# Pacing of the indirect row gathers on the GpSimd queue: a small scratch tile, a new semaphore and extra instructions in the gather loop

A Trainium2 kernel in raw Bass, reviewed for correctness before it was run.

## The reference

~~~python
import numpy as np
import jax
import jax.numpy as jnp
def _softmax(x, axis=-1):
    return jax.nn.softmax(x, axis=axis)
def _gelu(x):
    return jax.nn.gelu(x, approximate=True)
def _silu(x):
    return jax.nn.silu(x)
def _sigmoid(x):
    return jax.nn.sigmoid(x)
def _layernorm(x, axis=-1, eps=1e-05):
    m = jnp.mean(x, axis=axis, keepdims=True)
    v = jnp.var(x, axis=axis, keepdims=True)
    return (x - m) / jnp.sqrt(v + eps)
def _scatter_add(tgt, idx, src, axis=0):
    return tgt.at[idx].add(src)
def _segment_sum(src, seg, n):
    return jax.ops.segment_sum(src, seg, n)
kernel_name = 'mk_conv_preact_d2_conv_nchw1024_r2_9e8e17'
def setup_inputs(seed: int=0):
    np.random.seed(seed)
    _w = jnp.asarray
    def _rec_inputs():
        import jax
        import jax.numpy as jnp
        _gk = jax.random.key(seed)
        x = -0.0003929 + 0.9999 * jax.random.normal(jax.random.fold_in(_gk, 1), (16, 512, 32, 32), jnp.float32)
        return x
    x = _rec_inputs()
    def _L0_conv_setup():
        import jax, jax.numpy as jnp
        import numpy as np
        from jax import lax
        GROUPS = 8
        K = 3
        STRIDE = 1
        PAD = 1
        key = jax.random.key(seed)
        k1, k2, k3 = jax.random.split(key, 3)
        B, Cin, H, Wd = (16, 512, 32, 32)
        gin = Cin // GROUPS
        gout = 512 // GROUPS
        x = jax.random.normal(k1, (B, Cin, H, Wd), dtype=jnp.float32)
        W = jax.random.normal(k2, (GROUPS, gout, gin * K * K), dtype=jnp.float32) * 0.02
        b = jax.random.normal(k3, (GROUPS, gout), dtype=jnp.float32) * 0.02
        return {'x': x, 'W': W, 'b': b}
    _L0_conv_all = _L0_conv_setup()
    _L0_conv_in = {k: v for k, v in _L0_conv_all.items() if k in ('W', 'b')}
    del _L0_conv_all
    def _L1_conv_setup():
        import jax, jax.numpy as jnp
        import numpy as np
        EPS = 1e-05
        def _bn(x, g, b, m, v):
            s = (g / jnp.sqrt(v + EPS))[None, :, None, None]
            return (x - m[None, :, None, None]) * s + b[None, :, None, None]
        def _conv1x1(x, w, b):
            return jnp.einsum('bihw,oi->bohw', x, w) + b[None, :, None, None]
        def _conv3x3(x, w, b):
            y = jax.lax.conv_general_dilated(x, w, (1, 1), ((1, 1), (1, 1)), dimension_numbers=('NCHW', 'OIHW', 'NCHW'))
            return y + b[None, :, None, None]
        def _deform_conv3x3(x, offset, w, b):
            B, C, H, W = x.shape
            off = offset.reshape(B, 9, 2, H, W)
            dy, dx = (off[:, :, 0], off[:, :, 1])
            k = jnp.arange(9)
            ky = (k // 3 - 1).astype(x.dtype)
            kx = (k % 3 - 1).astype(x.dtype)
            hh = jnp.arange(H, dtype=x.dtype)
            ww = jnp.arange(W, dtype=x.dtype)
            py = hh[None, None, :, None] + ky[None, :, None, None] + dy
            px = ww[None, None, None, :] + kx[None, :, None, None] + dx
            y0 = jnp.floor(py)
            x0 = jnp.floor(px)
            ly = py - y0
            lx = px - x0
            y0i = y0.astype(jnp.int32)
            x0i = x0.astype(jnp.int32)
            xf = x.reshape(B, C, H * W)
            def gather(yi, xi):
                valid = (yi >= 0) & (yi < H) & (xi >= 0) & (xi < W)
                idx = jnp.clip(yi, 0, H - 1) * W + jnp.clip(xi, 0, W - 1)
                idx = idx.reshape(B, 1, -1)
                g = jnp.take_along_axis(xf, jnp.broadcast_to(idx, (B, C, idx.shape[-1])), axis=2)
                return g.reshape(B, C, 9, H, W) * valid[:, None].astype(x.dtype)
            v00 = gather(y0i, x0i)
            v01 = gather(y0i, x0i + 1)
            v10 = gather(y0i + 1, x0i)
            v11 = gather(y0i + 1, x0i + 1)
            wy1 = ly[:, None]
            wy0 = 1.0 - wy1
            wx1 = lx[:, None]
            wx0 = 1.0 - wx1
            val = v00 * wy0 * wx0 + v01 * wy0 * wx1 + v10 * wy1 * wx0 + v11 * wy1 * wx1
            Co = w.shape[0]
            return jnp.einsum('bckhw,ock->bohw', val, w.reshape(Co, C, 9)) + b[None, :, None, None]
        key = jax.random.key(seed)
        ks = jax.random.split(key, 24)
        B, Cin, H, W = (16, 512, 32, 32)
        C = 128
        f = jnp.float32
        d = {}
        d['x'] = jax.random.normal(ks[0], (B, Cin, H, W), f)
        d['conv1_w'] = jax.random.normal(ks[1], (C, Cin), f) * (1.0 / np.sqrt(Cin))
        d['conv1_b'] = jax.random.normal(ks[2], (C,), f) * 0.05
        d['bn1_g'] = jax.random.uniform(ks[3], (C,), f, 0.5, 1.5)
        d['bn1_b'] = jax.random.normal(ks[4], (C,), f) * 0.05
        d['bn1_m'] = jax.random.normal(ks[5], (C,), f) * 0.05
        d['bn1_v'] = jax.random.uniform(ks[6], (C,), f, 0.5, 1.5)
        d['off_w'] = jax.random.normal(ks[7], (18, C, 3, 3), f) * 0.01
        d['off_b'] = jax.random.normal(ks[8], (18,), f) * 0.01
        d['dconv_w'] = jax.random.normal(ks[9], (C, C, 3, 3), f) * (1.0 / np.sqrt(9 * C))
        d['dconv_b'] = jax.random.normal(ks[10], (C,), f) * 0.05
        d['bn2_g'] = jax.random.uniform(ks[11], (C,), f, 0.5, 1.5)
        d['bn2_b'] = jax.random.normal(ks[12], (C,), f) * 0.05
        d['bn2_m'] = jax.random.normal(ks[13], (C,), f) * 0.05
        d['bn2_v'] = jax.random.uniform(ks[14], (C,), f, 0.5, 1.5)
        d['conv2_w'] = jax.random.normal(ks[15], (4 * C, C), f) * (1.0 / np.sqrt(C))
        d['conv2_b'] = jax.random.normal(ks[16], (4 * C,), f) * 0.05
        d['bn3_g'] = jax.random.uniform(ks[17], (4 * C,), f, 0.5, 1.5)
        d['bn3_b'] = jax.random.normal(ks[18], (4 * C,), f) * 0.05
        d['bn3_m'] = jax.random.normal(ks[19], (4 * C,), f) * 0.05
        d['bn3_v'] = jax.random.uniform(ks[20], (4 * C,), f, 0.5, 1.5)
        return d
    _L1_conv_all = _L1_conv_setup()
    _L1_conv_in = {k: v for k, v in _L1_conv_all.items() if k in ('conv1_w', 'conv1_b', 'bn1_g', 'bn1_b', 'bn1_m', 'bn1_v', 'off_w', 'off_b', 'dconv_w', 'dconv_b', 'bn2_g', 'bn2_b', 'bn2_m', 'bn2_v', 'conv2_w', 'conv2_b', 'bn3_g', 'bn3_b', 'bn3_m', 'bn3_v')}
    del _L1_conv_all
    return {'x': x, 'L0_conv_W': _L0_conv_in['W'], 'L0_conv_b': _L0_conv_in['b'], 'L1_conv_conv1_w': _L1_conv_in['conv1_w'], 'L1_conv_conv1_b': _L1_conv_in['conv1_b'], 'L1_conv_bn1_g': _L1_conv_in['bn1_g'], 'L1_conv_bn1_b': _L1_conv_in['bn1_b'], 'L1_conv_bn1_m': _L1_conv_in['bn1_m'], 'L1_conv_bn1_v': _L1_conv_in['bn1_v'], 'L1_conv_off_w': _L1_conv_in['off_w'], 'L1_conv_off_b': _L1_conv_in['off_b'], 'L1_conv_dconv_w': _L1_conv_in['dconv_w'], 'L1_conv_dconv_b': _L1_conv_in['dconv_b'], 'L1_conv_bn2_g': _L1_conv_in['bn2_g'], 'L1_conv_bn2_b': _L1_conv_in['bn2_b'], 'L1_conv_bn2_m': _L1_conv_in['bn2_m'], 'L1_conv_bn2_v': _L1_conv_in['bn2_v'], 'L1_conv_conv2_w': _L1_conv_in['conv2_w'], 'L1_conv_conv2_b': _L1_conv_in['conv2_b'], 'L1_conv_bn3_g': _L1_conv_in['bn3_g'], 'L1_conv_bn3_b': _L1_conv_in['bn3_b'], 'L1_conv_bn3_m': _L1_conv_in['bn3_m'], 'L1_conv_bn3_v': _L1_conv_in['bn3_v']}
def reference(x, L0_conv_W, L0_conv_b, L1_conv_conv1_w, L1_conv_conv1_b, L1_conv_bn1_g, L1_conv_bn1_b, L1_conv_bn1_m, L1_conv_bn1_v, L1_conv_off_w, L1_conv_off_b, L1_conv_dconv_w, L1_conv_dconv_b, L1_conv_bn2_g, L1_conv_bn2_b, L1_conv_bn2_m, L1_conv_bn2_v, L1_conv_conv2_w, L1_conv_conv2_b, L1_conv_bn3_g, L1_conv_bn3_b, L1_conv_bn3_m, L1_conv_bn3_v):
    import jax
    import jax.numpy as jnp
    def _L0_conv_ref(x, W, b):
        import jax, jax.numpy as jnp
        import numpy as np
        from jax import lax
        GROUPS = 8
        K = 3
        STRIDE = 1
        PAD = 1
        B, Cin, H, Wd = x.shape
        G, gout, _ = W.shape
        gin = Cin // G
        kernel = W.reshape(G * gout, gin, K, K)
        out = lax.conv_general_dilated(x, kernel, window_strides=(STRIDE, STRIDE), padding=[(PAD, PAD), (PAD, PAD)], dimension_numbers=('NCHW', 'OIHW', 'NCHW'), feature_group_count=G)
        out = out + b.reshape(-1)[None, :, None, None]
        Ho = (H + 2 * PAD - K) // STRIDE + 1
        Wo = (Wd + 2 * PAD - K) // STRIDE + 1
        L = Ho * Wo
        out = out.reshape(B, G, gout, L).transpose(0, 1, 3, 2)
        out = out.reshape(B, G * gout, Ho, Wo)
        return out
    def _L1_conv_ref(x, conv1_w, conv1_b, bn1_g, bn1_b, bn1_m, bn1_v, off_w, off_b, dconv_w, dconv_b, bn2_g, bn2_b, bn2_m, bn2_v, conv2_w, conv2_b, bn3_g, bn3_b, bn3_m, bn3_v):
        import jax, jax.numpy as jnp
        import numpy as np
        EPS = 1e-05
        def _bn(x, g, b, m, v):
            s = (g / jnp.sqrt(v + EPS))[None, :, None, None]
            return (x - m[None, :, None, None]) * s + b[None, :, None, None]
        def _conv1x1(x, w, b):
            return jnp.einsum('bihw,oi->bohw', x, w) + b[None, :, None, None]
        def _conv3x3(x, w, b):
            y = jax.lax.conv_general_dilated(x, w, (1, 1), ((1, 1), (1, 1)), dimension_numbers=('NCHW', 'OIHW', 'NCHW'))
            return y + b[None, :, None, None]
        def _deform_conv3x3(x, offset, w, b):
            B, C, H, W = x.shape
            off = offset.reshape(B, 9, 2, H, W)
            dy, dx = (off[:, :, 0], off[:, :, 1])
            k = jnp.arange(9)
            ky = (k // 3 - 1).astype(x.dtype)
            kx = (k % 3 - 1).astype(x.dtype)
            hh = jnp.arange(H, dtype=x.dtype)
            ww = jnp.arange(W, dtype=x.dtype)
            py = hh[None, None, :, None] + ky[None, :, None, None] + dy
            px = ww[None, None, None, :] + kx[None, :, None, None] + dx
            y0 = jnp.floor(py)
            x0 = jnp.floor(px)
            ly = py - y0
            lx = px - x0
            y0i = y0.astype(jnp.int32)
            x0i = x0.astype(jnp.int32)
            xf = x.reshape(B, C, H * W)
            def gather(yi, xi):
                valid = (yi >= 0) & (yi < H) & (xi >= 0) & (xi < W)
                idx = jnp.clip(yi, 0, H - 1) * W + jnp.clip(xi, 0, W - 1)
                idx = idx.reshape(B, 1, -1)
                g = jnp.take_along_axis(xf, jnp.broadcast_to(idx, (B, C, idx.shape[-1])), axis=2)
                return g.reshape(B, C, 9, H, W) * valid[:, None].astype(x.dtype)
            v00 = gather(y0i, x0i)
            v01 = gather(y0i, x0i + 1)
            v10 = gather(y0i + 1, x0i)
            v11 = gather(y0i + 1, x0i + 1)
            wy1 = ly[:, None]
            wy0 = 1.0 - wy1
            wx1 = lx[:, None]
            wx0 = 1.0 - wx1
            val = v00 * wy0 * wx0 + v01 * wy0 * wx1 + v10 * wy1 * wx0 + v11 * wy1 * wx1
            Co = w.shape[0]
            return jnp.einsum('bckhw,ock->bohw', val, w.reshape(Co, C, 9)) + b[None, :, None, None]
        out = jax.nn.relu(_bn(_conv1x1(x, conv1_w, conv1_b), bn1_g, bn1_b, bn1_m, bn1_v))
        offset = _conv3x3(out, off_w, off_b)
        out = _deform_conv3x3(out, offset, dconv_w, dconv_b)
        out = _bn(out, bn2_g, bn2_b, bn2_m, bn2_v)
        out = _conv1x1(out, conv2_w, conv2_b)
        out = jax.nn.relu(_bn(out, bn3_g, bn3_b, bn3_m, bn3_v))
        return out
    def _gn(v, G=32, eps=1e-05):
        B_, C_, H_, W_ = v.shape
        g = v.reshape(B_, G, C_ // G, H_, W_)
        m = jnp.mean(g, axis=(2, 3, 4), keepdims=True)
        s = jnp.var(g, axis=(2, 3, 4), keepdims=True)
        return ((g - m) / jnp.sqrt(s + eps)).reshape(v.shape)
    def _ln_c(v, eps=1e-06):
        m = jnp.mean(v, axis=1, keepdims=True)
        s = jnp.var(v, axis=1, keepdims=True)
        return (v - m) / jnp.sqrt(s + eps)
    def _ln_t(v, eps=1e-05):
        m = jnp.mean(v, axis=-1, keepdims=True)
        s = jnp.var(v, axis=-1, keepdims=True)
        return (v - m) / jnp.sqrt(s + eps)
    def _to_tokens(v):
        B_, C_, H_, W_ = v.shape
        return v.reshape(B_, C_, H_ * W_).transpose(0, 2, 1)
    def _from_tokens(t, like):
        B_, C_, H_, W_ = like.shape
        return t.transpose(0, 2, 1).reshape(B_, C_, H_, W_)
    x = x + _L0_conv_ref(_gn(x), L0_conv_W, L0_conv_b)
    x = x + _L1_conv_ref(_gn(x), L1_conv_conv1_w, L1_conv_conv1_b, L1_conv_bn1_g, L1_conv_bn1_b, L1_conv_bn1_m, L1_conv_bn1_v, L1_conv_off_w, L1_conv_off_b, L1_conv_dconv_w, L1_conv_dconv_b, L1_conv_bn2_g, L1_conv_bn2_b, L1_conv_bn2_m, L1_conv_bn2_v, L1_conv_conv2_w, L1_conv_conv2_b, L1_conv_bn3_g, L1_conv_bn3_b, L1_conv_bn3_m, L1_conv_bn3_v)
    return x
_drawn_inputs = setup_inputs
def setup_inputs(seed=0):
    import zlib
    import numpy as np
    out = dict(_drawn_inputs(seed))
    spreads = {}
    factors = {'L0_conv_b': 3.177, 'L1_conv_off_b': 7.272}
    for name, (base, spread) in spreads.items():
        noise = np.random.default_rng([zlib.crc32(name.encode()), seed]).standard_normal(out[name].shape)
        drawn = base * np.exp(spread * noise) if base else spread * noise
        out[name] = jnp.asarray(drawn.astype(out[name].dtype))
    for name, factor in factors.items():
        out[name] = (out[name] * factor).astype(out[name].dtype)
    return out
~~~

## The kernel before

This version passed the check below.

Parts that the change does not touch are left out, as marked.

~~~python
import concourse.bass as bass
from concourse import mybir
from contextlib import ExitStack
def build_program(nc, x, w_group, b_group, w_in, w_off, b_off, w_def, w_out, bn, eye, fold, blocks, offset_fold,
                  grid, tables, out):
    f32, f16, i32, u32 = mybir.dt.float32, mybir.dt.float16, mybir.dt.int32, mybir.dt.uint32
    ALU = mybir.AluOpType
    ACT = mybir.ActivationFunctionType
    IMAGES, CHANNELS, HEIGHT, WIDTH = 16, 512, 32, 32
    PIX = HEIGHT * WIDTH
    HALF = PIX // 2
    HROWS = HEIGHT // 2
    QUADS = CHANNELS // 128
    GROUPS = 8
    GIN = CHANNELS // GROUPS
    TAPS = 9
    PITCH = WIDTH + 2
    PLANE = PITCH * (HEIGHT + 2)
    TILES = 9
    ROWS = TILES * 128
    HPLANE = PITCH * (HEIGHT + 3)
    NDX = ROWS + PITCH
    CH = 128
    OFFS = 2 * TAPS
    CHUNKS = 2 * TAPS
    SLOTS = CHUNKS
    SHIFT = 7
    RING = 3
    TBUFS = 3
    PER = 4
    ROW = 4 * CH
    COLS = PIX // GIN
    XBUFS = 4
    EPS = 1e-5
    ctx = ExitStack()
    with ctx:
        def sb(name, shape, dt):
            return ctx.enter_context(nc.sbuf_tensor("sb_" + name, shape, dt))
        def sem(name):
            return ctx.enter_context(nc.semaphore(name))
        xs = sb("xs", [128, XBUFS, QUADS, PIX], f32)
        split1 = sb("split1", [128, GROUPS, PLANE], f16)
        wg = sb("wg", [128, GROUPS, TAPS, 2 * GIN], f16)
        conv_sb = sb("conv_sb", [128, 3, PIX], f32)
        norm1 = sb("norm1", [128, PIX], f32)
        diff = sb("diff", [128, NDX + 2 * ROWS], f32)
        h_sb = sb("h_sb", [128, HPLANE], f32)
        h_split = sb("h_split", [128, 2, HPLANE], f16)
        table_sb = sb("table_sb", [128, TBUFS, ROW], f32)
        rows = sb("rows", [128, RING * PER, ROW], f32)
        val = sb("val", [128, 2, PER * CH], f32)
        valT = sb("valT", [128, 2, HALF], f32)
        w1 = sb("w1", [128, QUADS * CH], f32)
        w1_norm = sb("w1_norm", [128, QUADS * CH], f32)
        wo = sb("wo", [128, TAPS, 64], f16)
        wd = sb("wd", [128, TAPS * CH], f32)
        w2 = sb("w2", [128, QUADS * 128], f32)
        mid = sb("mid", [128, HALF], f32)
        res = sb("res", [128, QUADS, HALF], f32)
        eye_sb = sb("eye_sb", [128, 128], f32)
        blocks_sb = sb("blocks_sb", [128, 128], f32)
        fold_sb = sb("fold_sb", [128, GIN], f32)
        ofold_sb = sb("ofold_sb", [128, 2 * OFFS], f32)
        grid_sb = sb("grid_sb", [128, 8 * OFFS], f32)
        bias0 = sb("bias0", [128, GROUPS], f32)
        bias_off = sb("bias_off", [128, 1], f32)
        eps_sb = sb("eps_sb", [128, 1], f32)
        bn_sb = sb("bn_sb", [128, 6, 5], f32)
        bn_s = sb("bn_s", [128, 6], f32)
        bn_t = sb("bn_t", [128, 6], f32)
        bn_tmp = sb("bn_tmp", [128, 6], f32)
        raw2 = sb("raw2", [128, 2, 6], f32)
        sums1 = sb("sums1", [128, 2, QUADS], f32)
        mv2 = sb("mv2", [128, QUADS, 2], f32)
        gs1 = sb("gs1", [128, 6, QUADS], f32)
        gs2 = sb("gs2", [128, 6, QUADS], f32)
        h_bias = sb("h_bias", [128, 1], f32)
        pos = sb("pos", [128, 8 * OFFS], f32)
        posi = sb("posi", [128, 8 * OFFS], i32)
        posf = sb("posf", [128, 8 * OFFS], f32)
        posg = sb("posg", [128, 8 * OFFS], f32)
        frac = sb("frac", [128, 2, 8, TAPS, 2], f32)
        ridx = sb("ridx", [128, 2, 8, TAPS], i32)
        dx, dy, dxy = diff[:, 0:NDX], diff[:, NDX:NDX + ROWS], diff[:, NDX + ROWS:NDX + 2 * ROWS]
        offs_sb = w1_norm
        raw_wg = rows[:, :, :].rearrange("p a b -> p (a b)")[:, 0:GROUPS * TAPS * GIN]
        raw_wo = diff[:, 0:TAPS * OFFS]
        banks = [ctx.enter_context(nc.psum_tensor(f"bank{n}", [128, 512], f32)) for n in range(8)]
        pair_ps = banks[0:2]
        shuf_ps = banks[2]
        small_ps = banks[3]
        stat1_ps = small_ps[:, 0:2 * QUADS]
        stat2_ps = small_ps[:, 2 * QUADS:4 * QUADS]
        shift_ps = small_ps[:, 32:33]
        offT_ps = small_ps[:, 64:64 + 8 * OFFS]
        valT_ps = banks[4:6]
        def_ps = banks[6]
        out_ps = banks[7]
        weights_in = sem("weights_in")
        consts_in = sem("consts_in")
        pool_passed = sem("pool_passed")
        dve_passed = sem("dve_passed")
        zeroed = sem("zeroed")
        w_high = sem("w_high")
        w_rounded = sem("w_rounded")
        w_low = sem("w_low")
        bn_chain = sem("bn_chain")
        bn_sqrt = sem("bn_sqrt")
        x_loaded = [[sem(f"x_loaded{p}{q}") for q in range(QUADS)] for p in (0, 1)]
        sums_done = sem("sums_done")
        mean1_done = sem("mean1_done")
        read1_done = sem("read1_done")
        chain1 = sem("chain1")
        var1_done = sem("var1_done")
        root1_done = sem("root1_done")
        scale1_done = sem("scale1_done")
        norm1_done = sem("norm1_done")
        low1_done = sem("low1_done")
        stats2_done = sem("stats2_done")
        agg2_chain = sem("agg2_chain")
        mean2_done = sem("mean2_done")
        read2_done = sem("read2_done")
        square2 = sem("square2")
        recip2 = sem("recip2")
        var2_done = sem("var2_done")
        root2_done = sem("root2_done")
        scale2_done = sem("scale2_done")
        w1_done = sem("w1_done")
        shift_done = sem("shift_done")
        bias_done = sem("bias_done")
        conv_done = sem("conv_done")
        conv_out = sem("conv_out")
        shuf_done = sem("shuf_done")
        mid_done = sem("mid_done")
        in_done = sem("in_done")
        h_done = sem("h_done")
        h_high = sem("h_high")
        h_low = sem("h_low")
        diff_done = sem("diff_done")
        tile_done = sem("tile_done")
        tile_out = sem("tile_out")
        tile_stored = [sem(f"tile_stored{n}") for n in range(TBUFS)]
        off_done = sem("off_done")
        off_out = sem("off_out")
        offT_done = sem("offT_done")
        pos_chain = sem("pos_chain")
        pos_done = sem("pos_done")
        gathered = [[sem(f"gathered{n}_{i}") for i in range(PER)] for n in range(RING)]
        lerp_y = sem("lerp_y")
        val_done = sem("val_done")
        valT_done = sem("valT_done")
        val_out = sem("val_out")
        def_done = sem("def_done")
        d_out = sem("d_out")
        out_done = sem("out_done")
        relu_done = sem("relu_done")
        sum_done = sem("sum_done")
        stored = [sem(f"stored{n}") for n in range(QUADS)]
        N_CONSTS = 12
        POOL_GROUPS = 5
        def count(per, image, n):
            total = image * per + n
            return max(total, 0) if isinstance(image, int) else total
        def landed(image, c):
            return count(16 * CHUNKS // RING, image, 16 * (c // RING + 1))
        def run(eng, step):
            for t in (-2, -1, 0, 1):
                step(t, t % XBUFS, t >= 1, t >= 0, t >= -1, True)
            with eng.Fori(0, (IMAGES - 4) // XBUFS) as j:
                for k in range(2, 2 + XBUFS):
                    step(XBUFS * j + k, k % XBUFS, True, True, True, True)
            step(IMAGES - 2, (IMAGES - 2) % XBUFS, True, True, True, False)
            step(IMAGES - 1, (IMAGES - 1) % XBUFS, True, True, False, False)
            step(IMAGES, IMAGES % XBUFS, True, False, False, False)
        CONV_FIRST = {3: (3, 1), 4: (4, 0), 5: (4, 1), 6: (5, 0), 7: (5, 1), 8: (6, 1), 9: (7, 0),
                      12: (0, 1), 13: (1, 1)}
        CONV_THEN = {2: (3, 0), 7: (6, 0), 9: (7, 1), 11: (0, 0), 12: (1, 0), 16: (2, 0), 17: (2, 1)}
        NEXT_CONV = 11
        OUT_LATE = (6, 9)
        SHUFFLE = {5: (1, 0), 6: (1, 1), 8: (2, 0), 9: (2, 1), 10: (3, 0), 11: (3, 1), 15: (0, 0), 16: (0, 1)}
        NEXT_SHUFFLE = 12
        STATS = {2: 0, 7: 1, 10: 2, 12: 3}
        PARTS2 = (slice(0, 3), slice(3, 4))
        MEAN2, VAR2, ROOT2, SCALE2 = (11, 13), (11, 13), (11, 13), (12, 14)
        W1 = {13: (0, 1, 2), 14: (3,)}
        IN_CONV = {14: (0, 1), 15: (2, 3)}
        SHIFT_SLOT = 15
        H_SLOT = 16
        OFFSET = {17: 0, 0: 1, 1: 2, 2: 3}
        TABLE = {0: (1, 3), 1: (1, 3), 2: (0, 1, 3), 3: (1, 3)}
        TRANSPOSE_OFFSETS, COORDINATES = 3, 4
        SUMS = {0: 0, 2: 1, 4: 2, 5: 3}
        MEAN1, VAR1, ROOT1, SCALE1 = 6, 8, 8, 9
        APPLY = {9: 0, 11: 1, 13: 2, 15: 3}
        def tile_at(s, place):
            if place not in TABLE.get(s, ()):
                return None
            return sum(len(TABLE[r]) for r in TABLE if r < s) + TABLE[s].index(place)
        def plane(ap, row, col, nrows):
            v = ap[:, row * PITCH:(row + nrows) * PITCH]
            return v.rearrange("p (r c) -> p r c", c=PITCH)[:, :, col:col + WIDTH]
        def chunk_at(s, lag, t, tail, b):
            v = s - SHIFT - lag
            if v >= 0:
                return (t, 0, v) if b else (None, 0, 0)
            return (t - 1, 1, v + CHUNKS) if tail and v + CHUNKS >= 0 else (None, 0, 0)
        def outputs_at(s, lag, t, tail, b):
            for q in range(QUADS):
                image, back, c = chunk_at(s, lag + q, t, tail, b)
                if image is not None and c % TAPS == TAPS - 1:
                    yield image, back, c // TAPS, q
        block = ctx.enter_context(nc.Block())
        @block.sync
        def _(sp):
            def load_constants():
                sp.wait_ge(zeroed, 1)
                for dst, src in ((blocks_sb[:, :], blocks), (bias0[0:64, :], b_group), (bn_sb[:, :, :], bn),
                                 (fold_sb[:, :], fold), (w1[:, :], w_in), (bias_off[0:OFFS, :], b_off),
                                 (bias_off[64:64 + OFFS, :], b_off), (eye_sb[:, :], eye),
                                 (ofold_sb[:, :], offset_fold), (grid_sb[:, :], grid), (wd[:, :], w_def),
                                 (w2[:, :], w_out)):
                    sp.dma_start(dst, src).then_inc(consts_in, 16)
            def step(t, u, tail, b, a2, a1):
                new = t + 2
                if a1:
                    sp.wait_ge(sum_done, count(2 * QUADS, t - 2, 2 * QUADS))
                    sp.wait_ge(sums_done, count(2 * QUADS, t, 2 * QUADS))
                    for q in range(QUADS):
                        sp.dma_start(xs[:, (u + 2) % XBUFS, q, :], x[bass.ds(new, 1), q].rearrange("a p n -> (a p) n"))\
                          .then_inc(x_loaded[u % 2][q], 16)
                if not a2:
                    if a1:
                        load_constants()
                for s in range(SLOTS):
                    for m in [tile_at(s, place) for place in TABLE.get(s, ())] if b else ():
                        sp.wait_ge(tile_out, count(TILES, t, m + 1))
                        sp.dma_start(tables[u % 2][m * 128:(m + 1) * 128, :], table_sb[:, m % TBUFS, :])\
                          .then_inc(tile_stored[m % TBUFS], 16)
                    for image, _, half, q in outputs_at(s, 5, t, tail, b):
                        sp.wait_ge(sum_done, count(2 * QUADS, image, half * QUADS + q + 1))
                        dst = out[bass.ds(image, 1), q].rearrange("a p n -> (a p) n")
                        sp.dma_start(dst[:, half * HALF:(half + 1) * HALF], res[:, q, :]).then_inc(stored[q], 16)
            run(sp, step)
            for q in range(QUADS):
                sp.wait_ge(stored[q], 16 * IMAGES * 2)
        @block.gpsimd
        def _(pool):
            def step(t, u, tail, b, a2, a1):
                if not b:
                    return
                pool.wait_ge(pos_done, count(1, t, 1))
                for n in range(TBUFS):
                    pool.wait_ge(tile_stored[n], count(16 * TILES // TBUFS, t, 16 * TILES // TBUFS))
                for c in range(CHUNKS):
                    half, k = divmod(c, TAPS)
                    pool.wait_ge(val_done, count(CHUNKS, t, c - RING + 1))
                    pool.sem_inc(pool_passed, 1)
                    for i in range(PER):
                        pool.wait_ge(gathered[(c - 1) % RING][i], landed(t, c - 1))
                        pool.sem_inc(pool_passed, 1)
                        pool.indirect_dma_start(
                            out=rows[:, (c % RING) * PER + i, :], out_offset=None, in_=tables[u % 2],
                            in_offset=bass.IndirectOffsetOnAxis(
                                ap=ridx[:, u % 2, half * PER + i, k:k + 1].bitcast(u32), axis=0),
                        ).then_inc(gathered[c % RING][i], 16)
            pool.wait_ge(weights_in, 3 * 16)
            for g in range(POOL_GROUPS, GROUPS):
                nc.gpsimd.tensor_copy(wg[:, g, :, 0:GIN], raw_wg[:, g * TAPS * GIN:(g + 1) * TAPS * GIN]
                                      .rearrange("p (k o) -> p k o", o=GIN)).then_inc(w_high, 1)
            run(pool, step)
        @block.scalar
        def _(act):
            for dst, src in ((raw_wg[0:64, :], w_group), (raw_wg[64:128, :], w_group), (raw_wo, w_off)):
                act.dma_start(dst, src).then_inc(weights_in, 16)
            def batch_norms():
                act.wait_ge(consts_in, 16 * N_CONSTS)
                act.wait_ge(zeroed, 2)
                nc.scalar.activation(bn_tmp[:, :], bn_sb[:, :, 3], ACT.Sqrt, bias=eps_sb[:, 0:1]).then_inc(bn_sqrt, 1)
                act.wait_ge(bn_chain, 4)
            def value_out(image, c):
                act.wait_ge(valT_done, count(CHUNKS, image, c + 1))
                act.wait_ge(def_done, count(CHUNKS, image, c - 1))
                nc.scalar.activation(valT[:, c % 2, :], valT_ps[c % 2][:, :], ACT.Copy).then_inc(val_out, 1)
            def deform_out(image, half):
                act.wait_ge(def_done, count(CHUNKS, image, TAPS * (half + 1)))
                act.wait_ge(out_done, count(2 * QUADS, image, half * QUADS))
                nc.scalar.activation(mid[:, :], def_ps[:, :], ACT.Identity, bias=bn_t[:, 1:2],
                                     scale=bn_s[:, 1:2]).then_inc(d_out, 1)
            def relu_out(image, half, q):
                act.wait_ge(out_done, count(2 * QUADS, image, half * QUADS + q + 1))
                act.wait_ge(stored[q], count(32, image, 16 * half))
                nc.scalar.activation(res[:, q, :], out_ps[:, :], ACT.Relu, bias=bn_t[:, 2 + q:3 + q],
                                     scale=bn_s[:, 2 + q:3 + q]).then_inc(relu_done, 1)
            def conv_to_sbuf(image, g, half):
                act.wait_ge(conv_done, count(2 * GROUPS, image, 2 * g + half + 1))
                act.wait_ge(shuf_done, count(2 * QUADS, image, 2 * ((g - 3) // 2) + 2 if g >= 3 else 0))
                nc.scalar.activation(conv_sb[:, g % 3, half * HALF:(half + 1) * HALF], pair_ps[half][:, :],
                                     ACT.Identity, bias=bias0[:, g:g + 1]).then_inc(conv_out, 1)
            def step(t, u, tail, b, a2, a1):
                nxt, new = t + 1, t + 2
                un = (u + 2) % XBUFS
                def sum1(q, n):
                    act.wait_ge(x_loaded[u % 2][q], (new - u % 2) * 8 + 16)
                    if q == n == 0:
                        act.wait_ge(low1_done, count(2 * QUADS, new, 0))
                        act.wait_ge(mean1_done, count(1, new, 0))
                    act.wait_ge(sums_done, count(2 * QUADS, new, 2 * q + n))
                    nc.scalar.activation(norm1[:, :], xs[:, un, q, :], (ACT.Identity, ACT.Square)[n],
                                         accum_out=sums1[:, n, q:q + 1]).then_inc(sums_done, 1)
                def apply1(q):
                    act.wait_ge(scale1_done, count(1, new, 1))
                    act.wait_ge(low1_done, count(2 * QUADS, new, 2 * q))
                    nc.scalar.activation(norm1[:, :], xs[:, un, q, :], ACT.Identity, bias=gs1[:, 4, q:q + 1],
                                         scale=gs1[:, 3, q:q + 1]).then_inc(norm1_done, 1)
                def high1(q, e):
                    act.wait_ge(conv_done, count(2 * GROUPS, nxt, 4 * q + 4))
                    p = slice(64 * e, 64 * e + 64)
                    nc.scalar.activation(
                        plane(split1[p, 2 * q + e, :], 1, 1, HEIGHT),
                        xs[p, un, q, :].rearrange("p (r c) -> p r c", c=WIDTH), ACT.Identity,
                        bias=gs1[p, 4, q:q + 1], scale=gs1[p, 3, q:q + 1]).then_inc(norm1_done, 1)
                def root2(part):
                    quads = PARTS2[part]
                    act.wait_ge(var2_done, count(2, nxt, part + 1))
                    nc.scalar.activation(gs2[:, 2, quads], gs2[:, 1, quads], ACT.Sqrt, bias=eps_sb[:, 0:1])\
                      .then_inc(root2_done, 1)
                def scale_w1(q):
                    act.wait_ge(scale2_done, count(2, nxt, 1 + q // 3))
                    act.wait_ge(in_done, count(2, nxt, 0))
                    act.wait_ge(offT_done, count(1, t, 1))
                    w = slice(q * CH, (q + 1) * CH)
                    nc.scalar.activation(w1_norm[:, w], w1[:, w], ACT.Identity, scale=gs2[:, 3, q:q + 1])\
                      .then_inc(w1_done, 1)
                def h_out():
                    act.wait_ge(bias_done, count(1, nxt, 1))
                    act.wait_ge(tile_done, count(TILES, nxt, 0))
                    act.wait_ge(h_low, count(1, nxt, 0))
                    act.wait_ge(diff_done, count(3, nxt, 0))
                    for half in (0, 1):
                        act.wait_ge(in_done, count(2, nxt, half + 1))
                        nc.scalar.activation(
                            plane(h_sb[:, :], 1 + half * HROWS, 1, HROWS),
                            pair_ps[half][:, :].rearrange("p (r c) -> p r c", c=WIDTH), ACT.Relu,
                            bias=h_bias[:, 0:1], scale=bn_s[:, 0:1]).then_inc(h_done, 1)
                    act.wait_ge(h_done, count(2, nxt, 2))
                    act.wait_ge(off_done, count(1, nxt, 0))
                    nc.scalar.activation(h_split[:, 0, :], h_sb[:, :], ACT.Copy).then_inc(h_high, 1)
                def tile_to_sbuf(m):
                    act.wait_ge(tile_done, count(TILES, t, m + 1))
                    act.wait_ge(tile_stored[m % TBUFS], count(16 * TILES // TBUFS, t, 16 * (m // TBUFS)))
                    nc.scalar.activation(table_sb[:, m % TBUFS, :], shuf_ps[:, :], ACT.Copy).then_inc(tile_out, 1)
                def offsets_out():
                    act.wait_ge(off_done, count(1, t, 1))
                    act.wait_ge(in_done, count(2, t, 2))
                    nc.scalar.activation(offs_sb[:, :], small_ps[:, :], ACT.Identity, bias=bias_off[:, 0:1])\
                      .then_inc(off_out, 1)
                for s in range(SLOTS):
                    if s == 0 and a2:
                        conv_to_sbuf(nxt, *CONV_THEN[SLOTS - 1])
                    if s - 1 in CONV_THEN and (a1 if s > NEXT_CONV else a2):
                        conv_to_sbuf(new if s > NEXT_CONV else nxt, *CONV_THEN[s - 1])
                    if a2 and s == H_SLOT:
                        h_out()
                    image, _, c = chunk_at(s, 3, t, tail, b)
                    if image is not None and c % TAPS == TAPS - 1:
                        deform_out(image, c // TAPS)
                    if a1 and not a2 and s == MEAN1:
                        batch_norms()
                    if b and s == TRANSPOSE_OFFSETS:
                        offsets_out()
                    if a1 and s == ROOT1:
                        act.wait_ge(var1_done, count(1, new, 1))
                        nc.scalar.activation(gs1[:, 2, :], gs1[:, 1, :], ACT.Sqrt, bias=eps_sb[:, 0:1])\
                          .then_inc(root1_done, 1)
                    if b and tile_at(s, 0) is not None:
                        tile_to_sbuf(tile_at(s, 0))
                    if a1 and s in SUMS:
                        sum1(SUMS[s], 0)
                    if s in CONV_FIRST and s not in OUT_LATE and (a1 if s >= NEXT_CONV else a2):
                        conv_to_sbuf(new if s >= NEXT_CONV else nxt, *CONV_FIRST[s])
                    image, _, c = chunk_at(s, 1, t, tail, b)
                    if image is not None:
                        value_out(image, c)
                    for q in W1.get(s, ()) if a2 else ():
                        scale_w1(q)
                    if a2 and s in ROOT2:
                        root2(ROOT2.index(s))
                    for image, _, half, q in outputs_at(s, 4, t, tail, b):
                        relu_out(image, half, q)
                    if b and tile_at(s, 1) is not None:
                        tile_to_sbuf(tile_at(s, 1))
                    if a1 and s in APPLY:
                        apply1(APPLY[s])
                        high1(APPLY[s], 0)
                    if s in OUT_LATE and a2:
                        conv_to_sbuf(nxt, *CONV_FIRST[s])
                    if a1 and s in SUMS:
                        sum1(SUMS[s], 1)
                    if a1 and s in APPLY:
                        high1(APPLY[s], 1)
                    if b and tile_at(s, 3) is not None:
                        tile_to_sbuf(tile_at(s, 3))
            run(act, step)
        @block.vector
        def _(dve):
            nc.vector.memset(bias0[:, :], 0.0)
            nc.vector.memset(bias_off[:, :], 0.0).then_inc(zeroed, 1)
            nc.vector.memset(split1[:, :, :].rearrange("p a b -> p (a b)").bitcast(f32), 0.0)
            nc.vector.memset(wo[:, :, :].rearrange("p a b -> p (a b)").bitcast(f32), 0.0)
            nc.vector.memset(h_sb[:, :], 0.0)
            nc.vector.memset(eps_sb[:, :], EPS).then_inc(zeroed, 1)
            dve.wait_ge(weights_in, 3 * 16)
            for g in range(POOL_GROUPS):
                nc.vector.tensor_copy(wg[:, g, :, 0:GIN], raw_wg[:, g * TAPS * GIN:(g + 1) * TAPS * GIN]
                                      .rearrange("p (k o) -> p k o", o=GIN))
            dve.wait_ge(zeroed, 2)
            nc.vector.tensor_copy(wo[:, :, 0:OFFS], raw_wo.rearrange("p (k o) -> p k o", o=OFFS))\
              .then_inc(w_rounded, 1)
            dve.wait_ge(w_rounded, 1)
            for g in range(GROUPS):
                if g >= POOL_GROUPS:
                    dve.wait_ge(w_high, g - POOL_GROUPS + 1)
                nc.vector.tensor_tensor(wg[:, g, :, GIN:2 * GIN], raw_wg[:, g * TAPS * GIN:(g + 1) * TAPS * GIN]
                                        .rearrange("p (k o) -> p k o", o=GIN), wg[:, g, :, 0:GIN], ALU.subtract)
            nc.vector.tensor_tensor(wo[:, :, OFFS:2 * OFFS], raw_wo.rearrange("p (k o) -> p k o", o=OFFS),
                                    wo[:, :, 0:OFFS], ALU.subtract).then_inc(w_low, 1)
            dve.wait_ge(bn_sqrt, 1)
            nc.vector.reciprocal(bn_t[:, :], bn_tmp[:, :]).then_inc(bn_chain, 1)
            dve.wait_ge(bn_chain, 1)
            nc.vector.tensor_tensor(bn_s[:, :], bn_t[:, :], bn_sb[:, :, 0], ALU.mult)
            nc.vector.tensor_tensor(bn_tmp[:, :], bn_sb[:, :, 4], bn_sb[:, :, 2], ALU.subtract).then_inc(bn_chain, 1)
            dve.wait_ge(bn_chain, 2)
            nc.vector.tensor_tensor(bn_t[:, :], bn_tmp[:, :], bn_s[:, :], ALU.mult).then_inc(bn_chain, 1)
            dve.wait_ge(bn_chain, 3)
            nc.vector.tensor_tensor(bn_t[:, :], bn_t[:, :], bn_sb[:, :, 1], ALU.add).then_inc(bn_chain, 1)
            def step(t, u, tail, b, a2, a1):
                nxt, new = t + 1, t + 2
                def interpolate(image, parity, c):
                    half, k = divmod(c, TAPS)
                    first = (c % RING) * PER
                    for i in range(PER):
                        dve.wait_ge(gathered[c % RING][i], landed(image, c))
                        r = rows[:, first + i, :]
                        op = nc.vector.scalar_tensor_tensor(
                            r[:, 0:2 * CH], r[:, 2 * CH:4 * CH], frac[:, parity, half * PER + i, k, 0:1],
                            r[:, 0:2 * CH], ALU.mult, ALU.add)
                    op.then_inc(lerp_y, 1)
                    dve.wait_ge(valT_done, count(CHUNKS, image, c - 1))
                    dve.wait_ge(lerp_y, count(CHUNKS, image, c + 1))
                    for i in range(PER):
                        r = rows[:, first + i, :]
                        op = nc.vector.scalar_tensor_tensor(
                            val[:, c % 2, i * CH:(i + 1) * CH], r[:, CH:2 * CH],
                            frac[:, parity, half * PER + i, k, 1:2], r[:, 0:CH], ALU.mult, ALU.add)
                    op.then_inc(val_done, 1)
                def add_residual(image, buf, half, q):
                    dve.wait_ge(relu_done, count(2 * QUADS, image, half * QUADS + q + 1))
                    nc.vector.tensor_tensor(res[:, q, :], res[:, q, :],
                                            xs[:, buf, q, half * HALF:(half + 1) * HALF], ALU.add)\
                      .then_inc(sum_done, 1)
                def variance1():
                    dve.wait_ge(mean1_done, count(1, new, 1))
                    nc.vector.tensor_scalar(gs1[:, 0:2, :].rearrange("p a b -> p (a b)"), stat1_ps, 1.0 / PIX, None,
                                            ALU.mult).then_inc(read1_done, 1)
                    dve.wait_ge(read1_done, count(1, new, 1))
                    nc.vector.tensor_tensor(gs1[:, 5, :], gs1[:, 0, :], gs1[:, 0, :], ALU.mult).then_inc(chain1, 1)
# ... lines 467 to 488 left out
                def statistics2(q):
# ... lines 490 to 494 left out
                    dve.wait_ge(mean2_done, count(2, nxt, 0))
                    dve.sem_inc(dve_passed, 1)
                    nc.vector.bn_aggr(mv2[:, q, :], raw2[:, :, :]).then_inc(agg2_chain, 1)
                    dve.wait_ge(agg2_chain, count(2 * QUADS, nxt, 2 * q + 2))
# ... lines 499 to 591 left out
        def _(pe):
            pe.wait_ge(consts_in, 16 * N_CONSTS)
            def transpose_values(image, c):
                pe.wait_ge(val_done, count(CHUNKS, image, c + 1))
                pe.wait_ge(val_out, count(CHUNKS, image, c - 1))
                for i in range(PER):
                    op = nc.tensor.transpose(valT_ps[c % 2][:, i * CH:(i + 1) * CH],
                                             val[:, c % 2, i * CH:(i + 1) * CH], eye_sb[:, :])
                op.then_inc(valT_done, 1)
            def deform(image, c):
                half, k = divmod(c, TAPS)
                pe.wait_ge(val_out, count(CHUNKS, image, c + 1))
                if k == 0:
                    pe.wait_ge(d_out, count(2, image, half))
# ... lines 606 to 653 left out
            def step(t, u, tail, b, a2, a1):
# ... lines 655 to 700 left out
                def transpose_offsets():
                    pe.wait_ge(off_out, count(1, t, 1))
                    by_block = offT_ps.rearrange("p (h i c) -> p i h c", h=2, i=PER)
                    for i in range(PER):
                        op = nc.tensor.matmul(by_block[:, i], offs_sb[:, i * 128:(i + 1) * 128], ofold_sb[:, :],
                                              start=True, stop=True)
# ... lines 707 to 766 left out
def kernel(x, L0_conv_W, L0_conv_b, L1_conv_conv1_w, L1_conv_conv1_b, L1_conv_bn1_g, L1_conv_bn1_b, L1_conv_bn1_m,
# ... lines 768 to 793 left out
    args = [nc.dram_tensor(name, a.shape, mybir.dt.from_np(a.dtype), kind="ExternalInput").ap()
            for name, a in arrays.items()]
    tables = [nc.dram_tensor(f"table{n}", (9 * 128, 512), mybir.dt.float32, kind="Internal").ap() for n in (0, 1)]
    out = nc.dram_tensor("out", (16, 4, 128, 1024), mybir.dt.float32, kind="ExternalOutput").ap()
# ... lines 798 to 801 left out
~~~

## The change

The change spaces out the indirect gathers that GpSimd issues for the deformable convolution. After each gather the engine clears a small scratch tile, waits for that clear to complete through a new semaphore `paused`, and only then goes on to the next gather. The gathered data, its indices and its consumers stay as they were, so the result should be unchanged and only the rhythm of descriptor generation moves.

~~~diff
--- before.py
+++ after.py
@@ -71,8 +71,9 @@
         bn_tmp = sb("bn_tmp", [128, 6], f32)
         raw2 = sb("raw2", [128, 2, 6], f32)
         sums1 = sb("sums1", [128, 2, QUADS], f32)
         mv2 = sb("mv2", [128, QUADS, 2], f32)
+        pause = sb("pause", [128, 64], f32)
         gs1 = sb("gs1", [128, 6, QUADS], f32)
         gs2 = sb("gs2", [128, 6, QUADS], f32)
         h_bias = sb("h_bias", [128, 1], f32)
         pos = sb("pos", [128, 8 * OFFS], f32)
@@ -145,8 +146,9 @@
         offT_done = sem("offT_done")
         pos_chain = sem("pos_chain")
         pos_done = sem("pos_done")
         gathered = [[sem(f"gathered{n}_{i}") for i in range(PER)] for n in range(RING)]
+        paused = sem("paused")
         lerp_y = sem("lerp_y")
         val_done = sem("val_done")
         valT_done = sem("valT_done")
         val_out = sem("val_out")
@@ -262,8 +264,11 @@
                             out=rows[:, (c % RING) * PER + i, :], out_offset=None, in_=tables[u % 2],
                             in_offset=bass.IndirectOffsetOnAxis(
                                 ap=ridx[:, u % 2, half * PER + i, k:k + 1].bitcast(u32), axis=0),
                         ).then_inc(gathered[c % RING][i], 16)
+                        nc.gpsimd.memset(pause[:, :], 0.0).then_inc(paused, 1)
+                        pool.wait_ge(paused, count(CHUNKS * PER, t, c * PER + i + 1))
+                        pool.sem_inc(pool_passed, 1)
             pool.wait_ge(weights_in, 3 * 16)
             for g in range(POOL_GROUPS, GROUPS):
                 nc.gpsimd.tensor_copy(wg[:, g, :, 0:GIN], raw_wg[:, g * TAPS * GIN:(g + 1) * TAPS * GIN]
                                       .rearrange("p (k o) -> p k o", o=GIN)).then_inc(w_high, 1)
~~~

## The check

The check is the build for the chip, then a run in the instruction-level simulator with its race detector on. The run must end, and the outputs must be finite and agree with the reference within bounds. The ways it can end:

A. it passes
B. a data race: two accesses to the same memory (SBUF, PSUM or DRAM) that nothing orders, a PSUM bank conflict among them
C. a semaphore race: a wait that different increments can meet, or an increment or clear that is not ordered with a wait and can change what the wait sees
D. deadlock or hang: instructions wait on each other for ever, whether the build finds the cycle, the simulator stops, or the run times out
E. NaN or inf turns up in an output or on the way
F. wrong values: finite, but they differ from the reference by more than the check allows
G. a read of memory that was never written or still holds another tile's data, or an access out of bounds
H. the build refuses the kernel: no space, an operand or instruction that the hardware rules do not allow, or a check of the builder such as low-precision accumulation
I. the chip stops the program with an error

## The review, before the run

The change touches one new SBUF tensor, one new semaphore, the existing `pool_passed`, and the GpSimd instruction order.

**Counts on `paused`.** The only increment is `nc.gpsimd.memset(pause[:, :], 0.0).then_inc(paused, 1)`, once per (t, c, i). The wait is `count(CHUNKS * PER, t, c * PER + i + 1)`, which is 72t + 4c + i + 1.
- At t=0, c=0, i=0 it asks for 1 after one memset. At c=17, i=3 it asks for 72 after 72.
- Image 1 starts at 73.
- `run` passes `b` true for t = 0 and 1, for 2..13 in the `Fori` (three trips of four steps), and for 14 and 15. It is false for -2, -1 and 16, where `step` returns early.
- That makes 16 images and 1152 increments, and the last wait is for 1152. No trip asks for more than has been issued, and none is met early.
- Inside `Fori`, `t` is an expression. `count` then skips the `max`, which only matters for negative totals, and here the total is always positive.

**Semaphore race on `paused`.** One engine increments it and the same engine waits for the exact running total before the next increment. No other increment can satisfy the wait, and none is left without a wait at the end.

**`pause` buffer.** Only GpSimd writes it and nobody reads it. Successive memsets overwrite the same bytes, but each is separated from the next by the wait on `paused`. Each Q7 core writes its own partitions, so no cross-core hazard arises. No NaN can spread from a tile that is never read.

**Deadlock.** The memset has no wait of its own beyond queue order, so it always completes and releases the `paused` wait. That wait depends on no other engine. The gathers still wait on `val_done` for chunk c-3 and on `gathered` for chunk c-1, exactly as before, so no new cross-engine edge can close a cycle. GpSimd is slower, but 1152 short memsets of 64 columns are small beside 1152 gathers of 128 rows of 2 KiB.

**Ring reuse of `rows`.** It is still guarded by `val_done` at c - RING + 1 and by DVE's `landed(image, c)`. Extra GpSimd instructions can only add order. The start-up alias `raw_wg` is untouched.

**SBUF space.** The listed tensors sum to about 209,956 bytes per partition: `xs` 65,536, `rows` 24,576, `split1` 18,496, `wg` 18,432, `diff` 13,960, `conv_sb` 12,288 and so on. Padding adds perhaps 200 bytes and `pause` adds 256, giving about 210,400. The Trainium skill's SBUF page leaves about 208 KiB (212,992 bytes) after the descriptor scratch. Roughly 2.5 KB remain, so it is tight but fits. Later tensors shift by 256 bytes, which keeps their alignment.

**Semaphore supply.** There are about 84 named semaphores with `paused`, against the 256 on the core, of which some are reserved.

**Operand rules.** An fp32 memset into SBUF on GpSimd is legal and touches no PSUM. The `.then_inc` form and use inside a `Fori` match the VectorE code. Waiting on the engine's own semaphore has precedents in `lerp_y` and `agg2_chain`.

**Loop registers.** The new thresholds are distinct expressions of the loop variable, 288 of them in the GpSimd body. DVE and ACT already carry many such waits, so register pressure should be handled the same way.

**Least trusted place: `pool.sem_inc(pool_passed, 1)`.** It now fires nine times per chunk instead of five, so the total goes from 1440 to 2592. If another engine waited on `pool_passed`, that wait would open too early. SP, ACT, GpSimd and the visible DVE and PE code contain no such wait. The semaphore acts as a carrier instruction after a wait, like `dve_passed`. Parts of DVE and PE are not shown. However, `ridx` and `frac` are double-buffered by image parity, and DVE has already waited on `gathered` for the older image, so those paths need no wait on `pool_passed`.

**Numerics.** No value on the data path changes.

Chances: A 0.92, B 0.01, C 0.015, D 0.015, E 0.003, F 0.007, G 0.005, H 0.02, I 0.005.

Forecast: A.

## The result

The version passed the check. It also gave the right result on a Trainium2 chip.

## An earlier try

An earlier version of this change failed with a data race:

~~~text
RaceCondition: Single-core race (core 0)
WRITE(sb_pause) without proper synchronization with prior op WRITE(sb_pause) which is Pool instruction #9, but this WRITE is only synchronized with Pool instructions through #7.
Prior Instruction I-765 :  PL Memset out=[dt.float32@sb_pause_set:[[256, 128], [1, 256]]] mode=Const constant=0 
Current Instruction I-771 :  PL Memset out=[dt.float32@sb_pause_set:[[256, 128], [1, 256]]] mode=Const constant=0 
~~~

From that version to this one:

~~~diff
--- before.py
+++ after.py
@@ -66,19 +66,19 @@
         bias_off = sb("bias_off", [128, 1], f32)
         eps_sb = sb("eps_sb", [128, 1], f32)
         bn_sb = sb("bn_sb", [128, 6, 5], f32)
         bn_s = sb("bn_s", [128, 6], f32)
         bn_t = sb("bn_t", [128, 6], f32)
         bn_tmp = sb("bn_tmp", [128, 6], f32)
         raw2 = sb("raw2", [128, 2, 6], f32)
         sums1 = sb("sums1", [128, 2, QUADS], f32)
         mv2 = sb("mv2", [128, QUADS, 2], f32)
-        pause = sb("pause", [128, 256], f32)
+        pause = sb("pause", [128, 64], f32)
         gs1 = sb("gs1", [128, 6, QUADS], f32)
         gs2 = sb("gs2", [128, 6, QUADS], f32)
         h_bias = sb("h_bias", [128, 1], f32)
         pos = sb("pos", [128, 8 * OFFS], f32)
         posi = sb("posi", [128, 8 * OFFS], i32)
         posf = sb("posf", [128, 8 * OFFS], f32)
         posg = sb("posg", [128, 8 * OFFS], f32)
         frac = sb("frac", [128, 2, 8, TAPS, 2], f32)
         ridx = sb("ridx", [128, 2, 8, TAPS], i32)
@@ -141,18 +141,19 @@
         tile_done = sem("tile_done")
         tile_out = sem("tile_out")
         tile_stored = [sem(f"tile_stored{n}") for n in range(TBUFS)]
         off_done = sem("off_done")
         off_out = sem("off_out")
         offT_done = sem("offT_done")
         pos_chain = sem("pos_chain")
         pos_done = sem("pos_done")
         gathered = [[sem(f"gathered{n}_{i}") for i in range(PER)] for n in range(RING)]
+        paused = sem("paused")
         lerp_y = sem("lerp_y")
         val_done = sem("val_done")
         valT_done = sem("valT_done")
         val_out = sem("val_out")
         def_done = sem("def_done")
         d_out = sem("d_out")
         out_done = sem("out_done")
         relu_done = sem("relu_done")
         sum_done = sem("sum_done")
@@ -258,19 +259,21 @@
                     pool.sem_inc(pool_passed, 1)
                     for i in range(PER):
                         pool.wait_ge(gathered[(c - 1) % RING][i], landed(t, c - 1))
                         pool.sem_inc(pool_passed, 1)
                         pool.indirect_dma_start(
                             out=rows[:, (c % RING) * PER + i, :], out_offset=None, in_=tables[u % 2],
                             in_offset=bass.IndirectOffsetOnAxis(
                                 ap=ridx[:, u % 2, half * PER + i, k:k + 1].bitcast(u32), axis=0),
                         ).then_inc(gathered[c % RING][i], 16)
-                        nc.gpsimd.memset(pause[:, :], 0.0)
+                        nc.gpsimd.memset(pause[:, :], 0.0).then_inc(paused, 1)
+                        pool.wait_ge(paused, count(CHUNKS * PER, t, c * PER + i + 1))
+                        pool.sem_inc(pool_passed, 1)
             pool.wait_ge(weights_in, 3 * 16)
             for g in range(POOL_GROUPS, GROUPS):
                 nc.gpsimd.tensor_copy(wg[:, g, :, 0:GIN], raw_wg[:, g * TAPS * GIN:(g + 1) * TAPS * GIN]
                                       .rearrange("p (k o) -> p k o", o=GIN)).then_inc(w_high, 1)
             run(pool, step)
         @block.scalar
         def _(act):
             for dst, src in ((raw_wg[0:64, :], w_group), (raw_wg[64:128, :], w_group), (raw_wo, w_off)):
                 act.dma_start(dst, src).then_inc(weights_in, 16)
~~~

## Which parts matter

Each of these was run through the same check:

- the change without its part at lines 266 to 266 (from `pool.wait_ge(weights_in, 3 * 16)`) of the kernel before: passed the check

## Why

The version holds because the one new shared object, `pause`, has a single writer, and each write waits for the one before it to complete. The data path does not change.

**Write against write on `pause`.** The memset carries `.then_inc(paused, 1)`. Directly after it GpSimd executes `pool.wait_ge(paused, count(CHUNKS * PER, t, c * PER + i + 1))`. The next memset comes later on the same queue, so it cannot start until the previous one has signalled.

The earlier try decides this point. It had a bare `nc.gpsimd.memset(pause[:, :], 0.0)`, and the detector reported a WRITE to `sb_pause` against a prior WRITE at "Pool instruction #9", synchronized only "through #7". Both instructions are on Pool and both write the constant 0. Queue order and equal values were therefore not accepted as ordering.

The waits already between two memsets of one image, on `gathered[(c - 1) % RING][i]` and at a chunk's start on `val_done`, follow work of earlier chunks. They do not follow the memset just issued. The Trainium skill's GPSIMD Engine Reference gives the model: completion holds back what waits on the instruction's semaphore, not the next Pool instruction.

**Threshold arithmetic.** Each image issues 18 × 4 = 72 memsets, and the threshold is 72t + 4c + i + 1.
- Image 0 ends at 72 and image 1 starts at 73.
- Sixteen images end at 1152, which equals the total number of increments.
- Each wait is exactly the number of memsets issued so far, so it cannot be met early and cannot ask for one not yet issued.
- `step` returns at `if not b:` for t = -2, -1 and 16, so increments and waits are skipped together.

**Slips that would have broken it (not run).**
- Without the `+ 1`, the previous memset's increment meets the wait, and the latest memset is again unordered with the next.
- With `+ 2`, GpSimd waits for a memset that stands later in its own queue and stops for ever.
- With `CHUNKS` in place of `CHUNKS * PER`, image 0 is right, but image 1 asks for 19 when 73 have been issued. The waits then pass early.

**Gathers and `rows`.** The guards on slot reuse and on the previous chunk's gathers stand as before: `pool.wait_ge(val_done, count(CHUNKS, t, c - RING + 1))` and the `gathered` wait. The new wait depends only on GpSimd's own memset, so it adds no edge to another engine.

**`pool_passed`.** It now rises nine times a chunk instead of five. No shown line waits on it, and the run ended with right values.

**Space.** The tile adds 64 × 4 = 256 bytes per partition, and the build accepted it.

**The part left out.** Taking out the insertion before `pool.wait_ge(weights_in, 3 * 16)` removes the memset, its wait and the added `sem_inc`, and leaves the declarations. That also passed, so the pacing is not needed for a correct result under this check. It does not show what the pacing is worth in time.

**Not settled.** The fix changed several things at once: the width went from 256 to 64, and the increment, the wait and the extra `sem_inc` came in together. The tool message names missing synchronization. A narrower tile alone would still be written whole by each memset, so by that reasoning the increment and wait are the working part; the narrower tile alone was not run. Whether the added `pool.sem_inc(pool_passed, 1)` is needed was not run.

## On a chip

A simulator pass leaves open how the real Q7 cores interleave and what the extra instructions cost. The result states that this version gave the right result on a Trainium2 chip, but no timing is shown. Whether the earlier unsynchronized memsets would have done any harm on a chip was not run.

## The review in hindsight

The forecast was right. The deciding step was "each is separated from the next by the wait on `paused`", together with the count 72t + 4c + i + 1 checked across the image boundary and up to 1152. The failing earlier try lacked that increment and that wait.

One statement beside it is right about the cores but would not carry the verdict alone: "Each Q7 core writes its own partitions, so no cross-core hazard arises." It holds equally for the bare memset of the earlier try, and the detector refused that version. Used alone, it would have cleared a failing kernel. The same goes for "Extra GpSimd instructions can only add order": it is sound for `rows`, but an extra instruction also brings its own write, which must be ordered too.

Naming `pool_passed` as the least trusted place was reasonable, since its total changed, and the review looked for waits on it and found none in the printed code. The narrower risk was the threshold on `paused`: dropping its `+ 1` would leave successive memsets unordered again, as in the earlier try (not run). The review did verify that number.

## What to carry to other kernels

Under this check, a scratch tile in SBUF that nobody reads still needs ordering between its own writes. In the earlier try, two memsets of one tile on one GpSimd queue, both writing zero, were reported as a race. Put the increment on the instruction that writes, and wait for the exact running total before the next write. Check that total at the first trip, across the outer-loop boundary and at the last trip.
